# A change to a kernel

A Trainium2 kernel in raw Bass. Each change is traced through the code before it is run; then its result is given, and at the end why.

## The inputs

From the reference program:

~~~python
kernel_name = 'mk_xattn_ffn_d1_seqx_r4_a5bc08'
~~~

The reference program's inputs, by name, type and shape:

~~~text
x: float32 [8, 256, 256]
ctx_1024: float32 [8, 77, 256]
mask_Bx1xSxS2_ik1: int32 [8, 1, 256, 77]
L0_xattn_Wq: float32 [256, 256]
L0_xattn_bq: float32 [256]
L0_xattn_Wk: float32 [256, 256]
L0_xattn_bk: float32 [256]
L0_xattn_Wv: float32 [256, 256]
L0_xattn_bv: float32 [256]
L0_xattn_Wo: float32 [256, 256]
L0_xattn_bo: float32 [256]
L0_ffn_w_router: float32 [16, 256]
L0_ffn_gate_up_proj: float32 [16, 256, 1024]
L0_ffn_down_proj: float32 [16, 512, 256]
L0_ffn_w_gate: float32 [512, 256]
L0_ffn_w_up: float32 [512, 256]
L0_ffn_w_down: float32 [256, 512]
~~~

## The kernel

This version passes the check below. Parts that the changes do not touch are left out, as marked.

~~~python
from contextlib import ExitStack
import concourse.bass as bass
from concourse import mybir
F32 = mybir.dt.float32
F16 = mybir.dt.float16
BF16 = mybir.dt.bfloat16
I32 = mybir.dt.int32
ALU = mybir.AluOpType
ACT = mybir.ActivationFunctionType
AX_X = mybir.AxisListType.X
P = 128
EPS = 1e-5
MASKED = -1000000000.0
VISIBLE = 3e38
# ... lines 15 to 20 stand in the diff
    DC = D // P
    QT = S // P
    T = B * S
    NTT = T // P
    H = 16
    HD = D // H
    HC = H // DC
    HU = HC // 2
    VP = 3
    VW = VP * HD + 1
    SCALE = HD ** -0.5
    E = wrT.shape[2]
    FF = wdT.shape[1] * P
    FC = FF // P
# ... lines 35 to 40 stand in the diff
        def sb(name, shape, dt=F32):
            return ctx.enter_context(nc.sbuf_tensor(name, shape, dt))
        def sem(name):
            return ctx.enter_context(nc.semaphore(name))
# ... lines 45 to 51 stand in the diff
        ones = sb("ones", [P, P])
        before = sb("before", [P, P])
        headblk = sb("headblk", [P, HC])
# ... lines 55 to 66 left out
        w_r = sb("w_r", [P, DC, E])
        w_gu = sb("w_gu", [P, DC, 2 * FF])
        w_d = sb("w_d", [P, FC, D])
# ... lines 70 to 80 left out
        qT = [sb(f"qT{s}", [P, DC, S]) for s in range(2)]
# ... lines 82 to 90 left out
        probT = [sb(f"probT{s}", [K, 2, HU, P], F16) for s in range(2)]
        rden = [sb(f"rden{s}", [P, HC]) for s in range(2)]
        att_sum = [sb(f"att_sum{s}", [P, HC, HD]) for s in range(2)]
        att = sb("att", [P, QT, D])
        attT = sb("attT", [P, DC, S])
        x1 = sb("x1", [P, NTT, D])
        bn6b = sb("bn6b", [P, QT, 6])
# ... lines 98 to 103 stand in the diff
        top_l = sb("top_l", [P, NTT])
        pick = sb("pick", [P, NTT, E])
        top_w = sb("top_w", [P, NTT])
        onehot = sb("onehot", [P, NTT, E])
        eneg = sb("eneg", [P, NTT])
        eneg1 = sb("eneg1", [P, NTT])
        score = sb("score", [P, NTT])
# ... lines 111 to 115 left out
        tiles_e = sb("tiles_e", [P, E])
        upto_e = sb("upto_e", [P, E])
        prev_e = sb("prev_e", [P, E])
        adj = sb("adj", [P, E])
        off = sb("off", [P, NTT, E])
        slot_f = sb("slot_f", [P, NTT])
        slot = sb("slot", [P, NTT], I32)
# ... lines 123 to 136 stand in the diff
        ln_step, ve_ready, rstd_ready, xn_ready = sem("ln_step"), sem("ve_ready"), sem("rstd_ready"), sem("xn_ready")
        xres_ready, seen_ready, cap_ready = sem("xres_ready"), sem("seen_ready"), sem("cap_ready")
        hi_ready, lo_ready, val_ready, val_step, vals_ready, att_summed = (sem(n) for n in (
            "hi_ready", "lo_ready", "val_ready", "val_step", "vals_ready", "att_summed"))
        kv_psum, kv_out, kblk_ready = sem("kv_psum"), sem("kv_out"), sem("kblk_ready")
        xnT_psum, xnT_out, q_psum, q_out = sem("xnT_psum"), sem("xnT_out"), sem("q_psum"), sem("q_out")
        s_psum, s_masked, s_top, s_shifted = sem("s_psum"), sem("s_masked"), sem("s_top"), sem("s_shifted")
        exp_done, pt_psum, pt_out, pv_done = sem("exp_done"), sem("pt_psum"), sem("pt_out"), sem("pv_done")
        rden_ready, att_ready = sem("rden_ready"), sem("att_ready")
        attT_psum, attT_out, y_psum, x1_added = sem("attT_psum"), sem("attT_out"), sem("y_psum"), sem("x1_added")
        ln2_step, ve2_ready, rstd2_ready, xn2_ready = sem("ln2_step"), sem("ve2_ready"), sem("rstd2_ready"), sem("xn2_ready")
        xn2T_psum, xn2T_out, l_psum = sem("xn2T_psum"), sem("xn2T_out"), sem("l_psum")
        route_step, top_ready, eneg_ready, onehot_ready = sem("route_step"), sem("top_ready"), sem("eneg_ready"), sem("onehot_ready")
# ... lines 150 to 155 stand in the diff
        eh_ready, ed_psum, ys_ready = sem("eh_ready"), sem("ed_psum"), sem("ys_ready")
        ys_out = [sem(f"ys_out{s}") for s in range(2)]
        xb_in = [sem(f"xb_in{s}") for s in range(2)]
        token_ready, base_stored, xb_init = sem("token_ready"), sem("base_stored"), sem("xb_init")
# ... lines 160 to 171 stand in the diff
                return q, s, k
            return (q, 0, k + UB) if s else (q - 1, 1, k + UB)
        def slot_tiles(eng, body):
            for j in range(NBUF):
                body(0, j, j)
            with eng.Fori(1, NT // NBUF) as i:
# ... lines 178 to 182 left out
        def _(sp):
            def load_batch(b):
                s = b % 2
                sp.dma_start(ctx_in[s][:, :, :], ctxT[b]).then_inc(in_ready[s], 16)
                sp.dma_start(x_in[s][:, :, :], x[b].rearrange("(t p) d -> p t d", p=P)).then_inc(in_ready[s], 16)
                sp.dma_start(mask_in[s][:, :, :], mask[b, 0].rearrange("(t p) k -> p t k", p=P)).then_inc(in_ready[s], 16)
            load_batch(0)
            sp.dma_start(w_qkvo[:, 0:3], wqkvoT[:, 0:3]).then_inc(w_attn_in, 16)
            sp.dma_start(b_qk[:, :, :], qkbias).then_inc(w_attn_in, 16)
            sp.dma_start(b_vo[:, :, :], vobias.rearrange("(o a) d -> o a d", o=1).to_broadcast([P, 2, D])).then_inc(w_attn_in, 16)
# ... lines 193 to 196 left out
            sp.dma_start(w_d[:, :, :], wdT).then_inc(w_ffn_in, 16)
            sp.wait_ge(zero_ready, 3)
            sp.dma_start(slots_in.rearrange("(j p) d -> p j d", p=P),
                         no_token[:, :].rearrange("p (o d) -> p o d", o=1).to_broadcast([P, NT, D + 1])).then_inc(slots_zeroed, 16)
            for b in range(B - 2):
                sp.wait_ge(kv_psum, b + 1)
                sp.wait_ge(xn_ready, 2 * (b + 1))
                sp.wait_ge(xres_ready, b + 1)
                sp.wait_ge(seen_ready, b + 1)
                load_batch(b + 2)
            sp.wait_ge(tile_e_ready, 1)
            w_size = P * wexp.shape[2]
            experts = wexp.rearrange("e p n -> (e p n)")
            def load_rows(j, s):
                sp.dma_start(xs[s][:, :], slots_in[bass.ds(j * P, P)]).then_inc(xs_in[s], 16)
            def load_weights(at, s):
                sp.dma_start(w_e[s][:, :], experts[bass.ds(at, w_size)].rearrange("(p n) -> p n", p=P)).then_inc(we_in[s], 16)
            def load_tile(j, s):
                at = sp.value_load(tile_w[0:1, bass.ds(j, 1)], min_val=0, max_val=(E - 1) * w_size)
                sp.wait_ge(ed_psum, j + (1 - NBUF))
                load_rows(j, s)
                load_weights(at, s)
# ... lines 219 to 225 stand in the diff
                store_base(g)
            sp.wait_ge(scattered, 16 * NTT)
            for j in range(NBUF):
# ... lines 229 to 238 left out
        def _(pool):
            pool.memset(no_token[:, 0:D], 0.0).then_inc(zero_ready, 1)
# ... lines 241 to 244 left out
            pool.memset(ident[:, :], 0.0).then_inc(const_base, 1)
# ... lines 246 to 281 left out
            def spread_keys(q, s, c):
                b = 2 * q + s
                if c == 0:
                    pool.wait_ge(kv_out, DC * (b + 1))
                pool.tensor_tensor(kblk[s][:, c], kT[:, c:c + 1, :].to_broadcast([P, HC, K]),
                                   headblk[:, :].rearrange("p (h o) -> p h o", o=1).to_broadcast([P, HC, K]),
                                   ALU.mult).then_inc(kblk_ready, 1)
            def split_values(q, s, n, step):
                b = 2 * q + s
                part = lambda i: vals[s][:, :, i * HD:(i + 1) * HD]
# ... lines 292 to 300 left out
                else:
                    pool.wait_ge(val_step, 3 * b + 2)
                    pool.tensor_tensor(part(1), heads(left[1]), heads(no_token[0:K, 0:D]), ALU.add).then_inc(val_step, 1)
                    pool.wait_ge(val_step, 3 * b + 3)
                    pool.tensor_tensor(part(2), heads(left[1]), part(1), ALU.subtract).then_inc(vals_ready, 1)
            def shift(q, s, k):
                pool.wait_ge(s_top, UB * (2 * q + s) + (k + 1))
# ... lines 308 to 310 left out
            def low_part(q, s, k):
                pool.wait_ge(hi_ready, UB * (2 * q + s) + (k + 1))
                pool.tensor_tensor(prob_lo[k % 4][:, :, :], prob[k % 4][:, :, :], prob_hi[k % 4][:, :, :],
                                   ALU.subtract).then_inc(lo_ready, 1)
            def batch(q, s, n):
                nq, ns = (q + 1, 0) if s else (q, 1)
                for k in range(UB):
                    if k == 0 and n != B - 1:
                        rstd_first(nq, ns)
                    if k == 2 and n not in (0, 1):
                        rstd_second(q - 1, s)
                    shift(q, s, k)
                    if k >= 1 or n != 0:
# ... lines 324 to 333 stand in the diff
            for c in range(DC):
                spread_keys(0, 0, c)
            keep_residual(0, 0)
# ... lines 337 to 339 left out
            low_part(B // 2 - 1, 1, UB - 1)
# ... lines 341 to 344 left out
            pool.wait_ge(xs_ready, NTT)
            for t in range(NTT):
                pool.indirect_dma_start(slots_in, bass.IndirectOffsetOnAxis(ap=slot[:, t:t + 1], axis=0),
                                        xn2[:, t, :], None).then_inc(scattered, 16)
            tokens = out.rearrange("b s d -> (b s) d")
            def apart(i, j):
                if not isinstance(j, int) or j > 0:
                    pool.wait_ge(parted[i], j)
                pool.tensor_tensor(pool_carrier[:, i:i + 1], neghalf[0:1, 0:1], neghalf[0:1, 0:1], ALU.add).then_inc(parted[i], 1)
# ... lines 354 to 374 left out
        def _(pe):
            def project_kv(q, s):
# ... lines 377 to 380 left out
                for k in range(DC):
                    mm = pe.matmul(ps[0:K, bank_m[0], 2 * K:2 * K + D], ctx_in[s][:, k, :], w_qkvo[:, 2, k, :],
                                   start=(k == 0), stop=(k == DC - 1))
                mm.then_inc(kv_psum, 1)
            def transpose_xn(q, s):
                b = 2 * q + s
                pe.wait_ge(xn_ready, 2 * (b + 1))
                for c in range(DC):
                    for t in range(QT):
                        mm = pe.transpose(ps[:, bank_m[1], c * S + t * P:c * S + (t + 1) * P],
                                          xn[:, t, c * P:(c + 1) * P], ident[:, :])
                mm.then_inc(xnT_psum, 1)
            def project_q(q, s):
# ... lines 394 to 396 left out
                for c in range(DC):
                    for k in range(DC):
                        mm = pe.matmul(ps[:, bank_m[0], c * S:(c + 1) * S], w_qkvo[:, 0, k, c * P:(c + 1) * P],
# ... lines 400 to 413 left out
            def transpose_prob(q, s, k, started):
# ... lines 415 to 418 left out
                bank = ps[0:K, bank_pt[k % 2], :].bitcast(F16)
                for i, part in enumerate((prob_hi, prob_lo)):
                    for h in range(HU):
                        mm = pe.transpose(bank[:, (i * HU + h) * P:(i * HU + h + 1) * P], part[k % 4][:, h, :], ident16[:, :])
                mm.then_inc(pt_psum, 1)
            def attend(q, s, k, started):
                b = 2 * q + s
                u = UB * b + k
                c, g = (k // 2) % DC, k % 2
                pe.wait_ge(pt_out, u + 1)
# ... lines 429 to 437 stand in the diff
                mm.then_inc(pv_done, 1)
            def transpose_att(q, s):
                b = 2 * q + s
                pe.wait_ge(att_ready, UB // 2 * (b + 1))
                for c in range(DC):
                    for t in range(QT):
                        mm = pe.transpose(ps[:, bank_m[1], c * S + t * P:c * S + (t + 1) * P],
                                          att[:, t, c * P:(c + 1) * P], ident[:, :])
                mm.then_inc(attT_psum, 1)
            def project_out(q, s):
                b = 2 * q + s
                pe.wait_ge(attT_out, b + 1)
                for t in range(QT):
                    for k in range(DC):
# ... lines 452 to 457 stand in the diff
                pq, pp = (q, 0) if s else (q - 1, 1)
                last = n == B - 1
                for k in range(UB):
                    if k < UB - 1:
# ... lines 462 to 471 stand in the diff
                        project_kv(nq, ns)
                    if k == 2 and not last:
                        if n not in (0, 1):
                            pe.wait_ge(x1_added, b - 1)
# ... lines 476 to 489 stand in the diff
            pe.wait_ge(const_ready, 10)
            transpose_xn(0, 0)
            project_q(0, 0)
            scores(0, 0, 0, False)
# ... lines 494 to 532 stand in the diff
                for part, bank in ((0, bank_g[n]), (1, bank_u[n])):
                    for m in range(2):
# ... lines 535 to 541 stand in the diff
                if not first:
                    pe.wait_ge(shared_added, g - 1)
                for t in range(QT):
                    for k in range(FC):
                        mm = pe.matmul(ps[:, bank_d[s], t * D:(t + 1) * D], hT[s][:, k, t * P:(t + 1) * P], w_d[:, k, :],
                                       start=(k == 0), stop=(k == FC - 1))
                mm.then_inc(d_psum, 1)
            gate_up(0, 0, True)
            gate_up(0, 1, True)
            pe.wait_ge(onehot_ready, 1)
# ... lines 552 to 566 stand in the diff
            gate_up(1, 1, False)
# ... lines 568 to 583 stand in the diff
                    pe.wait_ge(xsT_out, j - 1)
                for c in range(DC):
                    mm = pe.transpose(ps[:, bank_x[s % 2], c * P:(c + 1) * P], xs[s][:, c * P:(c + 1) * P], ident[:, :])
                mm.then_inc(xsT_psum, 1)
            def expert_gate_up(j, s, q, first2):
# ... lines 589 to 592 left out
                for part, bank in ((0, bank_g[s % 2]), (1, bank_u[s % 2])):
                    for m in range(FC):
                        for k in range(DC):
                            col = k * 2 * FF + part * FF + m * P
                            mm = pe.matmul(ps[:, bank, m * P:(m + 1) * P], w_e[s][:, col:col + P], xsT[s % 2][:, k, :],
                                           start=(k == 0), stop=(k == DC - 1))
                    mm.then_inc(egu_psum, 1)
            def expert_down(j, s, first2):
                pe.wait_ge(eh_ready, j + 1)
                if not first2:
                    pe.wait_ge(ys_ready, j - 1)
                for k in range(FC):
                    col = DC * 2 * FF + k * D
# ... lines 606 to 613 stand in the diff
                if isinstance(j, int) and j == 0:
                    return
                expert_gate_up(j - 1, (s - 1) % NBUF, q - (s == 0), isinstance(j, int) and j <= 2)
# ... lines 617 to 631 left out
        def _(act):
            def read_xnT(q, s):
                act.wait_ge(xnT_psum, 2 * q + (s + 1))
                act.activation(xnT[:, :, :].rearrange("p c n -> p (c n)"), ps[:, bank_m[1], :], ACT.Copy).then_inc(xnT_out, 1)
            def read_q(q, s):
                act.wait_ge(q_psum, 2 * q + (s + 1))
                for c in range(DC):
                    act.activation(qT[s][:, c, :], ps[:, bank_m[0], c * S:(c + 1) * S], ACT.Identity,
                                   bias=bq_scaled[:, c:c + 1], scale=SCALE).then_inc(q_out, 1)
            def read_attT(q, s):
                act.wait_ge(attT_psum, 2 * q + (s + 1))
                act.activation(attT[:, :, :].rearrange("p c n -> p (c n)"), ps[:, bank_m[1], :], ACT.Copy).then_inc(attT_out, 1)
            def exponential(q, s, k):
                act.wait_ge(s_shifted, UB * (2 * q + s) + (k + 1))
                act.activation(prob[k % 4][:, :, :], prob[k % 4][:, :, :], ACT.Exp).then_inc(exp_done, 1)
            def read_probT(q, s, k, started):
                u = UB * (2 * q + s) + k
                act.wait_ge(pt_psum, u + 1)
                if started:
# ... lines 651 to 669 stand in the diff
            batches(act, batch)
# ... lines 671 to 680 stand in the diff
                act.wait_ge(gu_psum, 4 * g + 2 * n + 1)
                if started:
                    act.wait_ge(h_ready, 2 * g - 1 + n)
# ... lines 684 to 690 stand in the diff
                j = NBUF * q + s
                act.wait_ge(xsT_psum, j + 1)
                if known is None or known >= NBUF:
                    act.wait_ge(ys_out[s % 2], 32 * q + 16 * (s // 2 - 1))
                act.activation(token[s][:, :], xs[s][:, D:D + 1], ACT.Copy).then_inc(token_ready, 1)
                act.activation(xsT[s % 2][:, :, :].rearrange("p c n -> p (c n)"), ps[:, bank_x[s % 2], 0:DC * P],
                               ACT.Copy).then_inc(xsT_out, 1)
                if known != 0:
                    gate(j - 1, (s - 1) % 2)
# ... lines 700 to 706 stand in the diff
        def _(dve):
            def apart():
                dve.memset(carrier[:, :], 0.0)
            def ln1_stats(q, s):
# ... lines 711 to 719 left out
                dve.tensor_scalar(var_eps[:, :], mv[:, :, 1], EPS, None, ALU.add).then_inc(ve_ready, 1)
# ... lines 721 to 733 left out
            def read_kv(q, s, started):
                b = 2 * q + s
                dve.wait_ge(kv_psum, b + 1)
                if started:
                    dve.wait_ge(kblk_ready, DC * b)
                    dve.wait_ge(vals_ready, b)
                for c in range(DC):
                    dve.tensor_scalar(kT[:, c, :], ps[:, bank_m[0], c * K:(c + 1) * K], b_qk[:, 1, c:c + 1], None,
                                      ALU.add).then_inc(kv_out, 1)
                dve.tensor_tensor(val[:, :], ps[0:K, bank_m[0], 2 * K:2 * K + D], b_vo[0:K, 0, :], ALU.add).then_inc(val_ready, 1)
            def mask_scores(q, s, k, started):
# ... lines 745 to 752 left out
                dve.tensor_tensor(prob[k % 4][:, :, :], ps[:, bank_s[k % 2], 0:HU * K].rearrange("p (h k) -> p h k", h=HU),
                                  cap[s][:, t:t + 1, :].to_broadcast([P, HU, K]), ALU.min).then_inc(s_masked, 1)
            def find_top(q, s, k):
                dve.wait_ge(s_masked, UB * (2 * q + s) + (k + 1))
                dve.tensor_reduce(top[k % 4][:, :], prob[k % 4][:, :, :], AX_X, ALU.max).then_inc(s_top, 1)
            def high_part(q, s, k, started):
                u = UB * (2 * q + s) + k
                dve.wait_ge(exp_done, u + 1)
                if started:
                    dve.wait_ge(pt_psum, u - 3)
                dve.tensor_copy(prob_hi[k % 4][:, :, :], prob[k % 4][:, :, :]).then_inc(hi_ready, 1)
# ... lines 764 to 770 stand in the diff
                dve.reciprocal(rden[m % 2][:, :], o[:, :, VP * HD]).then_inc(rden_ready, 1)
                dve.tensor_reduce(att_sum[m % 2][:, :, :], o[:, :, 0:VP * HD].rearrange("p h (i d) -> p h d i", i=VP),
                                  AX_X, ALU.add).then_inc(att_summed, 1)
                dve.wait_ge(rden_ready, n + 1)
                dve.wait_ge(att_summed, n + 1)
                if m == 0 and started:
                    dve.wait_ge(attT_psum, 2 * q + s)
                dve.tensor_tensor(att[:, t, c * P:(c + 1) * P].rearrange("p (h d) -> p h d", h=HC), att_sum[m % 2][:, :, :],
                                  rden[m % 2][:, :].rearrange("p (h o) -> p h o", o=1).to_broadcast([P, HC, HD]),
                                  ALU.mult).then_inc(att_ready, 1)
            def add_attention(q, s):
# ... lines 782 to 784 left out
                here = x1[:, bass.ds(QT * b, QT), :]
                dve.tensor_tensor(here, ps[:, bank_m[1], :].rearrange("p (t d) -> p t d", t=QT), here, ALU.add).then_inc(x1_added, 1)
                dve.wait_ge(x1_added, b + 1)
                apart()
                for t in range(QT):
                    dve.bn_stats(bn6b[:, t, :], x1[:, bass.ds(QT * b + t, 1), :].rearrange("p o d -> p (o d)")).then_inc(ln2_step, 1)
                dve.wait_ge(ln2_step, 4 * b + 2)
                apart()
                for t in range(QT):
                    dve.bn_aggr(mvb[:, t, :], bn6b[:, t, :]).then_inc(ln2_step, 1)
                dve.wait_ge(ln2_step, 4 * b + 4)
                dve.tensor_scalar(var_eps2[:, :], mvb[:, :, 1], EPS, None, ALU.add).then_inc(ve2_ready, 1)
            def ln2_apply(q, s):
# ... lines 798 to 805 stand in the diff
                last = n == B - 1
                for k in range(UB):
                    if k == 0 and not last:
                        ln1_stats(nq, ns)
                    mask_scores(q, s, k, n != 0 or k >= 4)
                    if k >= 1 or n != 0:
                        high_part(*unit_at(q, s, k - 1), n != 0 or k >= 5)
# ... lines 813 to 829 stand in the diff
            read_mask(0, 0)
            read_kv(0, 0, False)
            ln1_apply(0, 0, False)
# ... lines 833 to 839 stand in the diff
            normalise(q7, 1, 3)
            add_attention(q7, 1)
            ln2_apply(q7, 1)
# ... lines 843 to 851 left out
            dve.wait_ge(l_psum, 1)
# ... lines 853 to 856 left out
            step(dve.tensor_tensor(logits[:, :, :], pick[:, :, :], over_t(rank_rev[:, :]), ALU.mult))
            step(dve.tensor_reduce(top_w[:, :], logits[:, :, :], AX_X, ALU.max))
            dve.tensor_tensor(onehot[:, :, :], over_t(rank_rev[:, :]), over_e(top_w[:, :]), ALU.is_equal).then_inc(onehot_ready, 1)
            dve.wait_ge(eneg_ready, 1)
# ... lines 861 to 866 stand in the diff
                dve.wait_ge(silu_done, 2 * g + n + 1)
                dve.wait_ge(gu_psum, 4 * g + 2 * n + 2)
                dve.tensor_tensor(hT[s][:, 2 * n:2 * n + 2, :].rearrange("p m n -> p (m n)"), act_g[n][:, :],
# ... lines 870 to 876 stand in the diff
            dve.wait_ge(cnt_psum, 1)
            cnt = ps[:, bank_cnt, 0:NTT * E].rearrange("p (t e) -> p t e", t=NTT)
            all_ = ps[:, bank_cnt, NTT * E:2 * NTT * E].rearrange("p (t e) -> p e t", t=NTT)
            flat = lambda a: a[:, :, :].rearrange("p e t -> p (e t)")
            step(dve.tensor_copy(tot[:, :, :], all_))
            step(dve.tensor_tensor_scan(flat(upto), ones[:, 0:1].to_broadcast([P, E * NTT]), flat(tot), 0.0, ALU.mult, ALU.add))
# ... lines 883 to 891 left out
            dve.tensor_scalar(tile_w[:, :], tile_e_f[:, :], float(E - 1), float(P * wexp.shape[2]), ALU.min, ALU.mult).then_inc(tile_e_ready, 1)
            step(dve.tensor_tensor(prev_e[:, :], upto_e[:, :], tiles_e[:, :], ALU.subtract))
            step(dve.scalar_tensor_tensor(adj[:, :], prev_e[:, :], float(P), prev[:, :, 0], ALU.mult, ALU.subtract))
            step(dve.tensor_tensor(off[:, :, :], cnt, prev[:, :, :].rearrange("p e t -> p t e"), ALU.add))
            step(dve.tensor_tensor(pick[:, :, :], off[:, :, :], over_t(adj[:, :]), ALU.add))
            step(dve.tensor_tensor(off[:, :, :], pick[:, :, :], onehot[:, :, :], ALU.mult))
            step(dve.tensor_reduce(slot_f[:, :], off[:, :, :], AX_X, ALU.add))
# ... lines 899 to 912 stand in the diff
                dve.tensor_tensor(hT[s % 2][:, :, 0:P], act_g[s % 2][:, :].rearrange("p (m n) -> p m n", m=FC),
                                  ps[:, bank_u[s % 2], :].rearrange("p (m n) -> p m n", m=FC), ALU.mult).then_inc(eh_ready, 1)
            def expert_rows(j, s, stored):
                dve.wait_ge(ed_psum, j + 1)
                if stored is not None:
# ... lines 918 to 921 left out
                dve.tensor_tensor(ys[s % 2][:, :], ps[:, bank_d[s % 2], 0:D], xb[s % 2][:, :], ALU.add).then_inc(ys_ready, 1)
# ... lines 923 to 938 left out
def kernel(x, ctx_1024, mask_Bx1xSxS2_ik1, L0_xattn_Wq, L0_xattn_bq, L0_xattn_Wk, L0_xattn_bk, L0_xattn_Wv,
# ... lines 940 to 946 left out
    gate_up = _chunked(np, a(L0_ffn_gate_up_proj))
    down = _chunked(np, a(L0_ffn_down_proj))
# ... lines 949 to 970 left out
~~~

## The check

Each version is built for the chip and then run in the instruction-level simulator with its race detector on. The run must end, and the outputs must be finite and agree with the reference within bounds. A version can fail by a data race, a semaphore race, a deadlock, NaN or inf, wrong values, a read of memory that it has not written, or a refusal by the build. The simulator fills memory that was never written with NaN and refuses most reads of bytes that still belong to an earlier tile.

## Change 1, to the kernel above

~~~diff
--- before.py
+++ after.py
@@ -15,6 +15,7 @@
 T_LAG = 3
 V_LAG = 4
 NBUF = 4
+EARLY = 3
 def xattn_moe(nc, x, ctxT, mask, wqkvoT, qkbias, vobias, wrT, wguT, wdT, wexp, out):
     B, S, D = x.shape
     K = ctxT.shape[3]
@@ -35,6 +36,8 @@
     NT = NTT + E - 1
     UB = QT * H // HU
     UT = UB // QT
+    NE = B - 1 - EARLY
+    R = B - NE
     assert UB == 8 and DC == 2 and QT == 2 and E == 16 and NTT == 16 and FC == 4 and B == 8
     ctx = ExitStack()
     with ctx:
@@ -45,7 +48,7 @@
         slots_in = nc.dram_tensor("slots_in", [NT * P, D + 1], F32, kind="Internal").ap()
         base = nc.dram_tensor("base", [T, D], F32, kind="Internal").ap()
         ps = ctx.enter_context(nc.psum_tensor("ps", [P, 8, 512], F32))
-        bank_s, bank_pt, bank_o, bank_m = (0, 1), (2, 3), (4, 5), (6, 7)
+        bank_s, bank_pt, bank_o, bank_f, bank_m = (0, 1), (2, 3), 4, 5, (6, 7)
         bank_g, bank_u, bank_d, bank_x = (0, 1), (2, 3), (4, 5), (6, 7)
         bank_cnt, bank_l = 4, 5
         ident = sb("ident", [P, P])
@@ -98,6 +101,7 @@
         mvb = sb("mvb", [P, QT, 2])
         var_eps2 = sb("var_eps2", [P, QT])
         rstd2 = sb("rstd2", [P, QT])
+        xn2_now = [sb(f"xn2_now{s}", [P, QT, D]) for s in range(2)]
         xn2 = sb("xn2", [P, NTT, D + 1])
         xn2T = sb("xn2T", [P, DC, T])
         logits = sb("logits", [P, NTT, E])
@@ -123,14 +127,15 @@
         le = sb("le", [1, NT, E])
         tile_e_f = sb("tile_e_f", [1, NT])
         tile_w = sb("tile_w", [1, NT], I32)
+        ratio = [sb(f"ratio{s}", [P, S]) for s in range(2)]
         act_g = [sb(f"act_g{s}", [P, 512]) for s in range(2)]
         hT = [sb(f"hT{s}", [P, FC, S]) for s in range(2)]
         w_e = [sb(f"w_e{s}", [P, DC * 2 * FF + FC * D]) for s in range(NBUF)]
         xs = [sb(f"xs{s}", [P, D + 1]) for s in range(NBUF)]
         token = [sb(f"token{s}", [P, 1], I32) for s in range(NBUF)]
-        xb = [sb(f"xb{s}", [P, D]) for s in range(2)]
-        xsT = [sb(f"xsT{s}", [P, DC, P]) for s in range(2)]
-        ys = [sb(f"ys{s}", [P, D]) for s in range(2)]
+        xsT = [qT[s][:, 0, :].rearrange("p (c n) -> p c n", c=DC) for s in range(2)]
+        ys = [qT[s][:, 1, :] for s in range(2)]
+        xb = [attT[:, s, :] for s in range(2)]
         w_attn_in, w_attn_rest_in, w_ffn_in = sem("w_attn_in"), sem("w_attn_rest_in"), sem("w_ffn_in")
         in_ready = [sem(f"in_ready{s}") for s in range(2)]
         const_base, const_ready, bq_ready, const_dve = sem("const_base"), sem("const_ready"), sem("bq_ready"), sem("const_dve")
@@ -150,6 +155,9 @@
         xs_ready, cnt_psum, slot_ready, tile_e_ready = sem("xs_ready"), sem("cnt_psum"), sem("slot_ready"), sem("tile_e_ready")
         zero_ready, slots_zeroed, scattered = sem("zero_ready"), sem("slots_zeroed"), sem("scattered")
         gu_psum, silu_done, h_ready, d_psum, shared_added = sem("gu_psum"), sem("silu_done"), sem("h_ready"), sem("d_psum"), sem("shared_added")
+        early_psum, early_exp, early_ratio, early_h, early_down, early_added = (sem(n) for n in (
+            "early_psum", "early_exp", "early_ratio", "early_h", "early_down", "early_added"))
+        xn2_kept, exp_step = sem("xn2_kept"), sem("exp_step")
         we_in = [sem(f"we_in{s}") for s in range(NBUF)]
         xs_in = [sem(f"xs_in{s}") for s in range(NBUF)]
         xsT_psum, xsT_out, egu_psum, esilu_done = sem("xsT_psum"), sem("xsT_out"), sem("egu_psum"), sem("esilu_done")
@@ -160,12 +168,11 @@
         parted = [sem(f"parted{i}") for i in range(2)]
         block = ctx.enter_context(nc.Block())
         def batches(eng, body):
-            body(0, 0, 0)
-            body(0, 1, 1)
+            for n in range(EARLY):
+                body(n // 2, n % 2, n)
             with eng.Fori(1, B // 2 - 1) as i:
-                body(i, 0, None)
                 body(i, 1, None)
-            body(B // 2 - 1, 0, B - 2)
+                body(i + 1, 0, None)
             body(B // 2 - 1, 1, B - 1)
         def unit_at(q, s, k):
             if k >= 0:
@@ -219,7 +226,10 @@
             for j in range(NBUF):
                 load_weights(sp.value_load(tile_w[0:1, j:j + 1], min_val=0, max_val=(E - 1) * w_size), j)
             def store_base(g):
-                sp.wait_ge(shared_added, g + 1)
+                if g < NE:
+                    sp.wait_ge(early_added, g + 1)
+                else:
+                    sp.wait_ge(shared_added, g + 1 - NE)
                 sp.dma_start(base[g * S:(g + 1) * S].rearrange("(t p) d -> p t d", p=P),
                              x1[:, QT * g:QT * (g + 1), :]).then_inc(base_stored, 16)
             for g in range(B - 2):
@@ -324,10 +334,10 @@
                         low_part(*unit_at(q, s, k - 1))
                     if n == B - 1:
                         continue
-                    if k in (2, 3):
-                        spread_keys(nq, ns, k - 2)
-                    if k == 4:
+                    if k == 2:
                         keep_residual(nq, ns)
+                    if k in (3, 4):
+                        spread_keys(nq, ns, k - 3)
                     if k in (5, 6):
                         split_values(nq, ns, None if n is None else n + 1, k - 5)
             rstd_first(0, 0)
@@ -429,9 +439,9 @@
                 if k == 0:
                     pe.wait_ge(vals_ready, b + 1)
                 if g == 0 and started:
-                    pe.wait_ge(att_ready, UB // 2 * b + (k // 2 - 1))
+                    pe.wait_ge(att_ready, UB // 2 * b + k // 2)
                 for h in range(HU):
-                    o = ps[:, bank_o[c], (g * HU + h) * VW:(g * HU + h + 1) * VW]
+                    o = ps[:, bank_o, (g * HU + h) * VW:(g * HU + h + 1) * VW]
                     v = vals[s][:, c * HC + g * HU + h, :]
                     pe.matmul(o, probT[k % 2][:, 0, h, :], v, start=True, stop=False)
                     mm = pe.matmul(o, probT[k % 2][:, 1, h, :], v, start=False, stop=True)
@@ -452,6 +462,43 @@
                         mm = pe.matmul(ps[:, bank_m[1], t * D:(t + 1) * D], attT[:, k, t * P:(t + 1) * P], w_qkvo[:, 3, k, :],
                                        start=(k == 0), stop=(k == DC - 1))
                 mm.then_inc(y_psum, 1)
+            def early_transpose(g, ns):
+                pe.wait_ge(xn2_ready, QT * (g + 1))
+                for c in range(DC):
+                    for t in range(QT):
+                        mm = pe.transpose(ps[:, bank_f, c * S + t * P:c * S + (t + 1) * P],
+                                          xn2_now[ns][:, t, c * P:(c + 1) * P], ident[:, :])
+                mm.then_inc(xn2T_psum, 1)
+            def early_gate_up(g, m, bank):
+                for part in range(2):
+                    col = part * FF + m * P
+                    for k in range(DC):
+                        mm = pe.matmul(ps[:, bank, part * S:(part + 1) * S], w_gu[:, k, col:col + P],
+                                       xn2T[:, k, bass.ds(g * S, S)], start=(k == 0), stop=(k == DC - 1))
+                mm.then_inc(early_psum, 1)
+            def early_down_tile(hs, t):
+                for k in range(FC):
+                    mm = pe.matmul(ps[:, bank_f, t * D:(t + 1) * D], hT[hs][:, k, t * P:(t + 1) * P], w_d[:, k, :],
+                                   start=(k == 0), stop=(k == FC - 1))
+                mm.then_inc(early_down, 1)
+            def early(q, s, k):
+                b = 2 * q + s
+                g = 2 * q + (s - EARLY)
+                if k == 1:
+                    pe.wait_ge(xn2T_out, g + 1)
+                    early_gate_up(g, 0, bank_f)
+                if k == 3:
+                    pe.wait_ge(early_h, FC * g + 1)
+                    early_gate_up(g, 1, bank_f)
+                if k == 4:
+                    pe.wait_ge(q_out, DC * (b + 2))
+                    early_gate_up(g, 2, bank_m[0])
+                if k == 5:
+                    pe.wait_ge(early_h, FC * g + 2)
+                    early_gate_up(g, 3, bank_f)
+                if k == 6:
+                    pe.wait_ge(early_h, FC * g + FC)
+                    early_down_tile(1 - s, 0)
             def batch(q, s, n):
                 b = 2 * q + s
                 nq, ns = (q + 1, 0) if s else (q, 1)
@@ -462,10 +509,16 @@
                         scores(q, s, k + 1, n != 0 or k >= 1)
                     elif not last:
                         scores(nq, ns, 0, True)
+                    if k == 1 and n is None:
+                        early_transpose(2 * q + (s - EARLY), 1 - s)
+                    if k == 3 and n is None:
+                        early(q, s, 3)
+                    if k == 7 and n is None:
+                        early_down_tile(1 - s, 1)
                     if k >= T_LAG or n != 0:
                         transpose_prob(*unit_at(q, s, k - T_LAG), n != 0 or k >= T_LAG + 2)
                     if k >= V_LAG or n != 0:
-                        attend(*unit_at(q, s, k - V_LAG), n != 0 or k >= V_LAG + 4)
+                        attend(*unit_at(q, s, k - V_LAG), n != 0 or k >= V_LAG + 2)
                     if k == 0 and not last:
                         pe.wait_ge(in_ready[ns], 48 * (nq + 1))
                         pe.wait_ge(q_out, DC * (b + 1))
@@ -476,14 +529,18 @@
                         transpose_xn(nq, ns)
                     if k == 3 and not last:
                         project_q(nq, ns)
-                    if k == 5 and n != 0:
+                    if k == 4 and n != 0:
                         if last:
                             pe.wait_ge(x1_added, b - 1)
                         else:
                             pe.wait_ge(xnT_out, b + 2)
                         transpose_att(pq, pp)
-                    if k == 7 and n != 0:
+                    if k == 6 and n != 0:
                         project_out(pq, pp)
+                    if k not in (3, 7) and n is None:
+                        early(q, s, k)
+                    if k == 0 and n == EARLY - 1:
+                        pe.wait_ge(w_ffn_in, 48)
             pe.wait_ge(w_attn_in, 48)
             pe.wait_ge(in_ready[0], 48)
             project_kv(0, 0)
@@ -494,39 +551,41 @@
             pe.wait_ge(w_attn_rest_in, 16)
             batches(pe, batch)
             q7 = B // 2 - 1
+            def router(g):
+                pe.wait_ge(xn2T_out, g + 1)
+                for t in range(QT * g, QT * (g + 1)):
+                    for k in range(DC):
+                        mm = pe.matmul(ps[:, bank_l, t * E:(t + 1) * E], xn2T[:, k, t * P:(t + 1) * P], w_r[:, k, :],
+                                       start=(k == 0), stop=(k == DC - 1))
+                return mm
+            pe.wait_ge(early_added, NE)
             for k in range(UB, UB + V_LAG):
                 if k - T_LAG < UB:
                     transpose_prob(q7, 1, k - T_LAG, True)
                 attend(q7, 1, k - V_LAG, True)
+                if k - UB < NE:
+                    router(k - UB)
             pe.wait_ge(x1_added, B - 1)
             transpose_att(q7, 1)
             project_out(q7, 1)
-            pe.wait_ge(w_ffn_in, 48)
-            for g in range(B):
-                pe.wait_ge(xn2_ready, QT * (g + 1))
-                if g == 0:
+            for g in range(NE, B):
+                if g < B - 2:
+                    pe.wait_ge(xn2_kept, g + 1)
+                else:
+                    pe.wait_ge(xn2_ready, QT * (g + 1))
+                if g >= NE + 2:
+                    pe.wait_ge(xn2T_out, g - 1)
+                elif g == NE + 1:
                     pe.wait_ge(x1_added, B)
-                    pe.wait_ge(att_ready, UB // 2 * B)
-                if g >= 2:
-                    pe.wait_ge(xn2T_out, g - 1)
                 for c in range(DC):
                     for t in range(QT):
                         mm = pe.transpose(ps[:, bank_x[g % 2], c * S + t * P:c * S + (t + 1) * P],
-                                          xn2[:, QT * g + t, c * P:(c + 1) * P], ident[:, :])
+                                          (xn2[:, QT * g + t, c * P:(c + 1) * P] if g < B - 2 else
+                                           xn2_now[g % 2][:, t, c * P:(c + 1) * P]), ident[:, :])
                 mm.then_inc(xn2T_psum, 1)
-                if g >= 1:
-                    router_logits = g - 1
-                    pe.wait_ge(xn2T_out, g)
-                    for t in range(QT * router_logits, QT * g):
-                        for k in range(DC):
-                            pe.matmul(ps[:, bank_l, t * E:(t + 1) * E], xn2T[:, k, t * P:(t + 1) * P], w_r[:, k, :],
-                                      start=(k == 0), stop=(k == DC - 1))
-            pe.wait_ge(xn2T_out, B)
-            for t in range(QT * (B - 1), NTT):
-                for k in range(DC):
-                    mm = pe.matmul(ps[:, bank_l, t * E:(t + 1) * E], xn2T[:, k, t * P:(t + 1) * P], w_r[:, k, :],
-                                   start=(k == 0), stop=(k == DC - 1))
-            mm.then_inc(l_psum, 1)
+                if g > NE:
+                    router(g - 1)
+            router(B - 1).then_inc(l_psum, 1)
             def gate_up(g, n, first):
                 if not first:
                     pe.wait_ge(h_ready, 2 * g - 1 + n)
@@ -535,7 +594,7 @@
                         col = part * FF + (2 * n + m) * P
                         for k in range(DC):
                             mm = pe.matmul(ps[:, bank, m * S:(m + 1) * S], w_gu[:, k, col:col + P],
-                                           xn2T[:, k, bass.ds(g * S, S)], start=(k == 0), stop=(k == DC - 1))
+                                           xn2T[:, k, bass.ds((g + NE) * S, S)], start=(k == 0), stop=(k == DC - 1))
                     mm.then_inc(gu_psum, 1)
             def down(g, s, first):
                 pe.wait_ge(h_ready, 2 * (g + 1))
@@ -552,15 +611,6 @@
             oh = onehot[:, :, :].rearrange("p t e -> p (t e)")
             pe.matmul(ps[:, bank_cnt, 0:NTT * E], before[:, :], oh, start=True, stop=True)
             pe.matmul(ps[:, bank_cnt, NTT * E:2 * NTT * E], ones[:, :], oh, start=True, stop=True).then_inc(cnt_psum, 1)
-            def group(q, s, first, last):
-                g = 2 * q + s
-                if not first:
-                    gate_up(g, 0, False)
-                    if s == 1:
-                        down(g - 1, 0, False)
-                    else:
-                        down(g - 1, 1, False)
-                    gate_up(g, 1, False)
             gate_up(1, 0, False)
             pe.wait_ge(slot_ready, 1)
             down(0, 0, True)
@@ -568,16 +618,10 @@
             gate_up(2, 0, False)
             down(1, 1, True)
             gate_up(2, 1, False)
-            with pe.Fori(0, (B - 4) // 2) as i:
-                for r in range(2):
-                    g = 2 * i + (3 + r)
-                    gate_up(g, 0, False)
-                    down(g - 1, r % 2, False)
-                    gate_up(g, 1, False)
-            gate_up(B - 1, 0, False)
-            down(B - 2, 0, False)
-            gate_up(B - 1, 1, False)
-            down(B - 1, 1, False)
+            gate_up(R - 1, 0, False)
+            down(R - 2, 0, False)
+            gate_up(R - 1, 1, False)
+            down(R - 1, 1, False)
             def transpose_rows(j, s, xq, first2):
                 pe.wait_ge(xs_in[s], 16 * (xq + 1))
                 if not first2:
@@ -606,8 +650,8 @@
                     mm = pe.matmul(ps[:, bank_d[s % 2], 0:D], hT[s % 2][:, k, 0:P], w_e[s][:, col:col + D],
                                    start=(k == 0), stop=(k == FC - 1))
                 mm.then_inc(ed_psum, 1)
-            pe.wait_ge(h_ready, 2 * B)
-            pe.wait_ge(shared_added, B)
+            pe.wait_ge(h_ready, 2 * R)
+            pe.wait_ge(shared_added, R)
             def tile(q, s, j=None):
                 j = NBUF * q + s if j is None else j
                 transpose_rows(j, s, q, j in (0, 1) if isinstance(j, int) else False)
@@ -651,19 +695,46 @@
                     act.wait_ge(pv_done, u - 1)
                 act.activation(probT[k % 2][:, :, :, :].rearrange("p i h n -> p (i h n)"),
                                ps[0:K, bank_pt[k % 2], :].bitcast(F16), ACT.Copy).then_inc(pt_out, 1)
+            def read_xn2T(g, bank):
+                act.wait_ge(xn2T_psum, g + 1)
+                act.activation(xn2T[:, :, bass.ds(g * S, S)], ps[:, bank, :].rearrange("p (c n) -> p c n", c=DC),
+                               ACT.Copy).then_inc(xn2T_out, 1)
+            def keep_xn2(q, s):
+                act.wait_ge(xn2_ready, 2 * QT * q + QT * (s + 1))
+                act.activation(xn2[:, bass.ds(2 * QT * q + QT * s, QT), 0:D], xn2_now[s][:, :, :], ACT.Copy).then_inc(xn2_kept, 1)
+            def gate_exp(g, m, bank):
+                done = FC * g + (m + 1)
+                act.wait_ge(early_psum, done)
+                act.activation(act_g[m % 2][:, S:2 * S], ps[:, bank, 0:S], ACT.Exp, scale=-1.0).then_inc(exp_step, 1)
+                act.wait_ge(exp_step, done)
+                act.activation(act_g[m % 2][:, 0:S], act_g[m % 2][:, S:2 * S], ACT.Copy, bias=1.0).then_inc(early_exp, 1)
             def batch(q, s, n):
                 nq, ns = (q + 1, 0) if s else (q, 1)
                 pq, pp = (q, 0) if s else (q - 1, 1)
+                g = 2 * q + (s - EARLY)
                 for k in range(UB):
+                    if n is None:
+                        if k == 2:
+                            gate_exp(g, 0, bank_f)
+                        if k == 5:
+                            gate_exp(g, 2, bank_m[0])
+                        if k == 6:
+                            gate_exp(g, 3, bank_f)
                     exponential(q, s, k)
+                    if k == 1 and n is None:
+                        read_xn2T(g, bank_f)
                     if k >= T_LAG or n != 0:
                         read_probT(*unit_at(q, s, k - T_LAG), n != 0 or k >= T_LAG + 2)
                     if k == 2 and n != B - 1:
                         read_xnT(nq, ns)
+                    if k == 3 and n is None:
+                        gate_exp(g, 1, bank_f)
                     if k == 3 and n != B - 1:
                         read_q(nq, ns)
-                    if k == 5 and n != 0:
+                    if k == 4 and n != 0:
                         read_attT(pq, pp)
+                    if k == 4 and n not in (0, 1):
+                        keep_xn2(q - 1, s)
             act.wait_ge(bq_ready, 1)
             read_xnT(0, 0)
             read_q(0, 0)
@@ -671,10 +742,10 @@
             for k in range(UB, UB + T_LAG):
                 read_probT(B // 2 - 1, 1, k - T_LAG, True)
             read_attT(B // 2 - 1, 1)
-            for g in range(B):
-                act.wait_ge(xn2T_psum, g + 1)
-                act.activation(xn2T[:, :, g * S:(g + 1) * S], ps[:, bank_x[g % 2], :].rearrange("p (c n) -> p c n", c=DC),
-                               ACT.Copy).then_inc(xn2T_out, 1)
+            for g in range(NE, B):
+                read_xn2T(g, bank_x[g % 2])
+                if g >= B - 2:
+                    keep_xn2(g // 2, g % 2)
             act.wait_ge(top_ready, 1)
             act.activation(eneg[:, :], top_l[:, :], ACT.Exp, scale=-1.0).then_inc(eneg_ready, 1)
             def silu(g, n, started):
@@ -684,7 +755,7 @@
                 act.activation(act_g[n][:, :], ps[:, bank_g[n], :], ACT.Silu).then_inc(silu_done, 1)
             silu(0, 0, False)
             silu(0, 1, False)
-            with act.Fori(1, B) as g:
+            with act.Fori(1, R) as g:
                 silu(g, 0, True)
                 silu(g, 1, True)
             def tile(q, s, known):
@@ -700,7 +771,7 @@
             def gate(j, s):
                 act.wait_ge(egu_psum, 2 * j + 1)
                 act.activation(act_g[s][:, :], ps[:, bank_g[s], :], ACT.Silu).then_inc(esilu_done, 1)
-            act.wait_ge(h_ready, 2 * B)
+            act.wait_ge(h_ready, 2 * R)
             slot_tiles(act, tile)
             gate(NT - 1, (NT - 1) % 2)
         @block.vector
@@ -764,7 +835,7 @@
             def normalise(q, s, m, started=True):
                 t, c = m // DC, m % DC
                 n = QT * DC * (2 * q + s) + m
-                o = ps[:, bank_o[c], 0:HC * VW].rearrange("p (h v) -> p h v", h=HC)
+                o = ps[:, bank_o, 0:HC * VW].rearrange("p (h v) -> p h v", h=HC)
                 dve.wait_ge(pv_done, 2 * n + 2)
                 if m > 1 or started:
                     dve.wait_ge(att_ready, n - 1)
@@ -798,8 +869,22 @@
                 b = 2 * q + s
                 dve.wait_ge(rstd2_ready, b + 1)
                 for t in range(QT):
-                    dve.tensor_scalar(xn2[:, bass.ds(QT * b + t, 1), 0:D], x1[:, bass.ds(QT * b + t, 1), :], mvb[:, t, 0:1],
+                    dve.tensor_scalar(xn2_now[s][:, t, :], x1[:, bass.ds(QT * b + t, 1), :].rearrange("p o d -> p (o d)"), mvb[:, t, 0:1],
                                       rstd2[:, t:t + 1], ALU.subtract, ALU.mult).then_inc(xn2_ready, 1)
+            def early_hidden(q, s, m, bank):
+                g = 2 * q + (s - EARLY)
+                done = FC * g + (m + 1)
+                dve.wait_ge(early_exp, done)
+                dve.reciprocal(ratio[m % 2][:, :], act_g[m % 2][:, 0:S]).then_inc(early_ratio, 1)
+                dve.wait_ge(early_ratio, 2 * done - 1)
+                dve.tensor_tensor(ratio[m % 2][:, :], ratio[m % 2][:, :], ps[:, bank, 0:S], ALU.mult).then_inc(early_ratio, 1)
+                dve.wait_ge(early_ratio, 2 * done)
+                dve.tensor_tensor(hT[1 - s][:, m, :], ps[:, bank, S:2 * S], ratio[m % 2][:, :], ALU.mult).then_inc(early_h, 1)
+            def add_early(q, s):
+                g = 2 * q + (s - EARLY)
+                dve.wait_ge(early_down, QT * (g + 1))
+                here = x1[:, bass.ds(QT * g, QT), :]
+                dve.tensor_tensor(here, ps[:, bank_f, :].rearrange("p (t d) -> p t d", t=QT), here, ALU.add).then_inc(early_added, 1)
             def batch(q, s, n):
                 nq, ns = (q + 1, 0) if s else (q, 1)
                 pq, pp = (q, 0) if s else (q - 1, 1)
@@ -813,17 +898,32 @@
                     find_top(q, s, k)
                     if k == 0 and not last:
                         read_mask(nq, ns)
+                    if k == 1 and n != 0:
+                        normalise(pq, pp, 2)
                     if k == 1 and not last:
                         ln1_apply(nq, ns, True)
-                        read_kv(nq, ns, True)
                     if k == 1 and n not in (0, 1):
                         add_attention(q - 1, s)
+                    if k == 2 and not last:
+                        read_kv(nq, ns, True)
+                    if k == 2 and n is None:
+                        early_hidden(q, s, 0, bank_f)
+                    if k == 3 and n != 0:
+                        normalise(pq, pp, 3)
                     if k == 3 and n not in (0, 1):
                         ln2_apply(q - 1, s)
-                    if k in (0, 2, 4) and n != 0:
-                        normalise(pq, pp, k // 2 + 1, n != 1 or k > 0)
-                    if k == 6:
+                    if k == 4 and n is None:
+                        early_hidden(q, s, 1, bank_f)
+                    if k == 5:
                         normalise(q, s, 0, n != 0)
+                    if k == 5 and n is None:
+                        early_hidden(q, s, 2, bank_m[0])
+                    if k == 6 and n is None:
+                        early_hidden(q, s, 3, bank_f)
+                    if k == 7:
+                        normalise(q, s, 1, n != 0)
+                    if k == 7 and n is None:
+                        add_early(q, s)
             dve.wait_ge(w_attn_in, 48)
             dve.wait_ge(const_ready, 10)
             ln1_stats(0, 0)
@@ -833,7 +933,6 @@
             batches(dve, batch)
             q7 = B // 2 - 1
             high_part(q7, 1, UB - 1, True)
-            normalise(q7, 1, 1)
             add_attention(q7, 0)
             normalise(q7, 1, 2)
             ln2_apply(q7, 0)
@@ -861,6 +960,7 @@
             step(dve.tensor_scalar(eneg1[:, :], eneg[:, :], 1.0, None, ALU.add))
             step(dve.reciprocal(score[:, :], eneg1[:, :]))
             dve.wait_ge(xn2T_psum, B)
+            dve.wait_ge(xn2_kept, B)
             for t in range(NTT):
                 dve.tensor_scalar(xn2[:, t, 0:D], xn2[:, t, 0:D], score[:, t:t + 1], None, ALU.mult).then_inc(xs_ready, 1)
             def hidden_out(g, n, s):
@@ -870,7 +970,7 @@
                                   ps[:, bank_u[n], :], ALU.mult).then_inc(h_ready, 1)
             def add_shared(g, s):
                 dve.wait_ge(d_psum, g + 1)
-                here = x1[:, bass.ds(QT * g, QT), :]
+                here = x1[:, bass.ds(QT * (g + NE), QT), :]
                 dve.tensor_tensor(here, ps[:, bank_d[s], :].rearrange("p (t d) -> p t d", t=QT), here, ALU.add).then_inc(shared_added, 1)
             hidden_out(0, 0, 0)
             hidden_out(0, 1, 0)
@@ -899,14 +999,14 @@
             dve.tensor_copy(slot[:, :], slot_f[:, :]).then_inc(slot_ready, 1)
             hidden_out(1, 0, 1)
             hidden_out(1, 1, 1)
-            with dve.Fori(0, (B - 2) // 2) as i:
+            with dve.Fori(0, (R - 2) // 2) as i:
                 for r in range(2):
                     g = 2 * i + (2 + r)
                     hidden_out(g, 0, r)
                     add_shared(g - 2, r)
                     hidden_out(g, 1, r)
-            add_shared(B - 2, 0)
-            add_shared(B - 1, 1)
+            add_shared(R - 2, 0)
+            add_shared(R - 1, 1)
             def expert_hidden(j, s, first2):
                 dve.wait_ge(esilu_done, j + 1)
                 dve.wait_ge(egu_psum, 2 * (j + 1))
~~~

### Trace

1. The hunks in the diff's order.
- Constants: `EARLY = 3`, `NE = 8-1-3 = 4`, `R = 4`.
- PSUM: `bank_o` becomes bank 4 alone; `bank_f` is bank 5.
- SBUF: adds `xn2_now[2]` and `ratio[2]`; `xsT`, `ys` become views of `qT`, `xb` of `attT`.
- Semaphores: `early_*`, `xn2_kept`, `exp_step`.
- `batches`: three unrolled bodies, a loop, one tail body.
- SP: `store_base` takes `early_added` for g < 4.
- Pool: `keep_residual` at k=2, `spread_keys` at k=3,4.
- PE: `attend` wait, early FFN steps, att transpose at k=4, `project_out` at k=6, router tail, shared FFN for groups 4..7.
- ACT: `read_xn2T`, `keep_xn2`, `gate_exp`.
- DVE: `early_hidden`, `add_early`, normalise order, `ln2_apply` into `xn2_now`.

2. Space. Added per partition: `xn2_now` 2×2×256×4 = 4096 bytes, `ratio` 2×1024 = 2048, so 6144. Removed: `xb`, `xsT`, `ys`, 2048 each, 6144. Net zero.

3. Loop cover. Bodies run for batches 0, 1, 2; `Fori(1, 3)` gives (1,1),(2,0) then (2,1),(3,0), batches 3..6; then batch 7. With `n is None`, `g = 2*q + (s - EARLY)` is 0,1,2,3, which is exactly NE groups. The parity of g is 1-s, matching `hT[1 - s]` and `xn2_now[1 - s]`.

4. One `bank_o`. Its columns end at 8×49 = 392 of 512. Can `attend` for pair m overwrite m-1 unread? It waits `att_ready >= 4*b + k//2`, which is completion of normalise m-1; that multiply itself waits `rden_ready` and `att_summed`, so both PSUM reads are over. Start skipping: n=0 sets `started` at k >= 6, unit 2, the first reuse. Closed.
Does the order still progress? Units 0,1 run at PE k=4,5 and DVE normalises m=0 at k=5; units 2,3 at k=6,7, m=1 at k=7; units 4,5 at the next k=0,1, m=2 at k=1; units 6,7 at k=2,3, m=3 at k=3. Each normalise precedes the attend that needs it. `transpose_att` at k=4 needs `att_ready 4*b`, given by DVE k=3; normalise m=0 at k=5 needs `attT_psum`, given by PE k=4. No cycle.

5. Early chain, first trip: batch 3, g=0.
- PE k=1 waits `xn2_ready 2`, from `ln2_apply` of batch 0, in batch 2 at k=3. Transposes go to bank 5; ACT k=1 copies after `exponential(1)`; PE `early(1)` waits `xn2T_out 1`, then writes m=0.
- ACT k=2 runs `gate_exp(0)`, DVE k=2 `early_hidden(0)`, `early_h` 1. PE k=3 waits `early_h 1` before m=1 overwrites bank 5.
- PE k=4 puts m=2 in bank 6 after `q_out DC*(b+2)` = 10, i.e. batch 4's q read. PE k=5 waits `early_h 2`, m=3 in bank 5.
- PE k=6 waits `early_h 4`; the down product fills bank 5 at k=6 and 7. DVE k=7 waits `early_down 2`, then adds.
Can DVE k=6 wait on PE k=6? `early_hidden(3)` needs `gate_exp(3)`, which needs PE k=5 only. ACT k=5 needs PE k=4. The last trip, batch 6 and g=3, gives `early_h` 16 and `early_added` 4. No deadlock. Bank 6's next writer, for batches 3 to 5 `project_kv` of the following batch, comes behind PE's full `early_h` wait.

6. Does `early_transpose` of the next batch overwrite bank 5 before `add_early` read it? It waits only `xn2_ready`, which for g was reached at k=3 of the previous batch, before that batch's `add_early` at k=7. The wait does not cover it. Another route: PE k=1 first runs `scores(q, s, 2)`. The lines of `scores` are left out, but bank_s has two banks and its `started` argument turns true exactly at unit 2, consistent with a wait on `s_masked` of unit 0. That mask instruction is later on DVE than `add_early`. The Trainium skill states that the VectorE queue is strict FIFO, and that the next op normally starts only when the pipe has emptied; its warning concerns a same-engine read after write, whereas here another engine waits on a later DVE completion. The ordering is indirect and partly rests on an unprinted wait, but no failure is shown.

7. `xn2_now` reuse. Batch b writes `xn2_now[s]` at k=3; the next write of that slot is two batches later. The transposing reader is followed explicitly: `xn2T_psum`, `xn2T_out`, `early_psum`, `early_exp`, then DVE's wait. The other reader, `keep_xn2` at ACT k=4, is followed on ACT by exponentials whose `exp_done` DVE waits on in `high_part`. ACT is also strict FIFO, so its read is over. `keep_xn2(q - 1, s)` waits 2*(b-1) increments, exactly batch b-2.

8. `act_g` and `ratio` reuse. `gate_exp(2)` overwrites `act_g[0]`, last read by `early_hidden(0)`. PE waited `early_h 4g+1` before issuing m=2, so `early_psum` carries it; m=3 has `early_h 4g+2`. `exp_step` covers ACT's write-then-read. `early_ratio` rises by two per m, and waits 2*done-1 and 2*done cover both reads. Each tensor op has one PSUM input. Values: g·1/(1+exp(-g))·u is SiLU times up, and column `part*FF + m*P` matches the layout. `ACT.Copy` with a constant bias of 1.0: ScalarE applies scale and bias before the function, so 1+exp results.

9. `bank_m[1]`: xn transpose at k=2 waits `x1_added b-1`; att transpose at k=4 waits `xnT_out b+2`; `project_out` at k=6 waits `attT_out`. For the last batch `x1_added` 6 covers adds 0..5; after it `x1_added` 7 precedes `transpose_att(q7, 1)`. Closed.

10. Moved reads. `read_kv` at DVE k=2 feeds `spread_keys` at Pool k=3, and scores of the next batch start at PE k=7. `w_ffn_in` is waited at k=0 of batch 2, before any use of `w_gu`, `w_d`, `w_r`.

11. Tail. PE waits `early_added 4`, so bank 5 is free for `router(0..3)`; their `xn2T_out` counts are already 4. Groups 4,5 wait `xn2_kept` 5,6 and read `xn2`; 6,7 use `xn2_now[0]` and `[1]`. Bank 7 is guarded by `x1_added 8`, reuse by `xn2T_out` 5,6. ACT reads four more and keeps 6 and 7, so `xn2_kept` reaches 8 before DVE scales `xn2`. DVE's dropped normalise m=1 now stands at k=7 of batch 7.

12. Shared FFN with R=4. PE issues gate_up 0..3 and down 0..3; ACT silu 0 then 1..3; the DVE loop is one trip, g=2,3, then adds 2 and 3. `shared_added` and `h_ready` end at 4 and 8, which later waits name. The offset `g + NE` appears in both the xn2T read and the x1 add. `store_base` uses `g + 1 - NE`.

13. Aliases. `xsT` takes 256 elements of `qT[s][:, 0]`, `ys` the disjoint other half; the last `scores` is far behind. `xb` lies in `attT`, last read by `project_out(q7, 1)`. The lines around `xb_init` and the gather are left out; nothing printed makes that alias fail.

14. Weighing. Counts, banks and progress close. The riskiest access is `early_transpose` into bank 5 after `add_early`; it is closed by DVE order through the mask op and `scores(q, s, k + 1, ...)`, with part of that wait unseen. The `xb` alias is a lesser doubt. The forecast is that the check is met.

Verdict before the run: it passes the check (chance of passing: 75 in 100).

### Result

The version passed the check.

## Why change 1 passed

A near version failed with a data race:

~~~text
PsumBankConflict: PSUM bank conflict (core 0): Activation READ(ps) and the earlier PE WRITE(ps) both use PSUM bank 5, partitions 0-31, and nothing orders them: the earlier instruction is PE instruction #473 and engine Activation is only synchronized with PE instructions through #471.
Prior Instruction I-1651 :  PE Matmult out=[dt.float32@ps_set+2816:[[4096, 128], [1, 256]]] in=[dt.float32@xn2T_set:R[PE_tmp_1647][[4096, 128], [1, 256]], dt.float32@w_gu_set+1536:[[2048, 128], [1, 128]]] start_tensor_calc=False stop_tensor_calc=True tile_size=(128, 128) tile_position=(0, 0)  update:S[early_up]++1
[cut]
~~~

From that version to this one:

~~~diff
--- before.py
+++ after.py
@@ -156,6 +156,6 @@
         zero_ready, slots_zeroed, scattered = sem("zero_ready"), sem("slots_zeroed"), sem("scattered")
         gu_psum, silu_done, h_ready, d_psum, shared_added = sem("gu_psum"), sem("silu_done"), sem("h_ready"), sem("d_psum"), sem("shared_added")
-        early_gate, early_up, early_exp, early_ratio, early_h, early_down, early_added = (sem(n) for n in (
-            "early_gate", "early_up", "early_exp", "early_ratio", "early_h", "early_down", "early_added"))
+        early_psum, early_exp, early_ratio, early_h, early_down, early_added = (sem(n) for n in (
+            "early_psum", "early_exp", "early_ratio", "early_h", "early_down", "early_added"))
         xn2_kept, exp_step = sem("xn2_kept"), sem("exp_step")
         we_in = [sem(f"we_in{s}") for s in range(NBUF)]
@@ -471,10 +471,10 @@
                 mm.then_inc(xn2T_psum, 1)
             def early_gate_up(g, m, bank):
-                for part, ready in ((0, early_gate), (1, early_up)):
+                for part in range(2):
                     col = part * FF + m * P
                     for k in range(DC):
                         mm = pe.matmul(ps[:, bank, part * S:(part + 1) * S], w_gu[:, k, col:col + P],
                                        xn2T[:, k, bass.ds(g * S, S)], start=(k == 0), stop=(k == DC - 1))
-                    mm.then_inc(ready, 1)
+                mm.then_inc(early_psum, 1)
             def early_down_tile(hs, t):
                 for k in range(FC):
@@ -705,5 +705,5 @@
             def gate_exp(g, m, bank):
                 done = FC * g + (m + 1)
-                act.wait_ge(early_gate, done)
+                act.wait_ge(early_psum, done)
                 act.activation(act_g[m % 2][:, S:2 * S], ps[:, bank, 0:S], ACT.Exp, scale=-1.0).then_inc(exp_step, 1)
                 act.wait_ge(exp_step, done)
@@ -879,5 +879,4 @@
                 dve.wait_ge(early_ratio, 2 * done - 1)
                 dve.tensor_tensor(ratio[m % 2][:, :], ratio[m % 2][:, :], ps[:, bank, 0:S], ALU.mult).then_inc(early_ratio, 1)
-                dve.wait_ge(early_up, done)
                 dve.wait_ge(early_ratio, 2 * done)
                 dve.tensor_tensor(hT[1 - s][:, m, :], ps[:, bank, S:2 * S], ratio[m % 2][:, :], ALU.mult).then_inc(early_h, 1)
~~~

The easiest place to break is one early gate/up step. `early_gate_up` writes the gate half, columns 0 to 255, and then the up half, columns 256 to 511, of the same `bank`. ScalarE reads the gate half in `gate_exp` as soon as its wait is met.

The Trainium skill's PSUM page states the rule: two engines must not use one bank and 32-partition quadrant at once, disjoint columns included. The simulator's message enforces the same.

The near version put `mm.then_inc(ready, 1)` inside the part loop, and `gate_exp` waited `early_gate`. That released ScalarE after the gate half, while the up matmuls were still to write that bank. The message fits. The prior Matmult starts at 2816 = 5*512 + 256, the up half of bank 5, and increments `early_up`. Activation was synchronized through #471, and the conflicting write is #473, two matmuls later, as DC = 2 gives.

This version issues `mm.then_inc(early_psum, 1)` once, after both parts, and `gate_exp` waits `early_psum`. VectorE's reads come after `early_exp`, so they inherit that order. PE's next write to the same bank then waits `early_h`, or, for the next bank 5 transpose, follows `add_early` only through VectorE order and the wait inside `scores`, whose lines are left out.

The trace in hindsight. The forecast was right. The deciding risk was only partly reached. Step 5 follows bank 5 from write to read and step 8 uses `early_psum` only to order the reuse of `act_g`, but neither asks whether ScalarE may read the gate half while PE still writes the up half of that bank. The single increment after both parts is never named as the protection. Step 14 ranks `early_transpose` after `add_early` as the riskiest access. Step 6 rested there on the left-out wait inside `scores`, and step 13 on left-out lines for the `xb` alias. The pass settles both doubts for the simulator's check and shows nothing about the chip.

To carry over. When one PSUM bank is filled by several matmul groups in different columns of the same 32-partition quadrants, check that the semaphore releasing another engine's read comes after the last group written there, not after the columns it reads, unless PE waits for that read before it writes the next group.
